# A change to a kernel

A Trainium2 kernel in raw Bass. Each change is traced through the code before it is run; then its result is given, and at the end why.

## The inputs

From the reference program:

~~~python
kernel_name = 'mk_gnn_resnorm_d4_gnn_r64_39b743'
~~~

The reference program's inputs, by name, type and shape:

~~~text
x: float32 [50000, 128]
src: int32 [25000]
dst: int32 [25000]
edge_weight: float32 [25000]
edge_weight1: float32 [25000, 1]
L0_gnn_W_edge: float32 [257, 128]
L0_gnn_b_edge: float32 [128]
L0_gnn_W_node: float32 [256, 128]
L0_gnn_b_node: float32 [128]
L1_gnn_q_w0: float32 [128, 128]
L1_gnn_q_b0: float32 [128]
L1_gnn_k_w0: float32 [128, 128]
L1_gnn_k_b0: float32 [128]
L1_gnn_v_w0: float32 [128, 128]
L1_gnn_v_b0: float32 [128]
L1_gnn_s_w0: float32 [128, 128]
L1_gnn_s_b0: float32 [128]
L1_gnn_q_w1: float32 [128, 128]
L1_gnn_q_b1: float32 [128]
L1_gnn_k_w1: float32 [128, 128]
L1_gnn_k_b1: float32 [128]
L1_gnn_v_w1: float32 [128, 128]
L1_gnn_v_b1: float32 [128]
L1_gnn_s_w1: float32 [128, 128]
L1_gnn_s_b1: float32 [128]
L2_gnn_W_l: float32 [128, 128]
L2_gnn_b_l: float32 [128]
L2_gnn_W_r: float32 [128, 128]
L2_gnn_b_r: float32 [128]
L2_gnn_W_e: float32 [1, 128]
L2_gnn_att: float32 [4, 32]
L2_gnn_bias: float32 [128]
L2_gnn_ln_w: float32 [128]
L2_gnn_ln_b: float32 [128]
L3_gnn_W: float32 [128, 128]
~~~

## The kernel

This version passes the check below. Parts that the changes do not touch are left out, as marked.

~~~python
from contextlib import ExitStack
import concourse.bass as bass
from concourse import mybir
from concourse.alu_op_type import AluOpType as ALU
F32 = mybir.dt.float32
BF16 = mybir.dt.bfloat16
I32 = mybir.dt.int32
U8 = mybir.dt.uint8
ACT = mybir.ActivationFunctionType
AX_X = mybir.AxisListType.X
P = 128
NODES, EDGES = 50000, 25000
TILE = 512
STEPS = 49
# ... lines 15 to 17 left out
COLS = EDGE_ROWS // P
HALF = COLS // 2
FAR = float(2 ** 100)
# ... lines 21 to 35 left out
class Step:
    def __init__(self, i, c):
        self.i, self.c = i, c
    def tile(self, lag):
        t = Tile(self.i, self.c - lag)
        return None if isinstance(t.n, int) and not 0 <= t.n < STEPS else t
    def group(self, lag):
        g = Tile(self.i, self.c - lag)
        if isinstance(g.n, int) and not 0 <= g.n <= STEPS:
            return None, 0, 0
        return g, (0 if self.tile(lag) else 2), (3 if self.tile(lag + 1) else 2)
def run_steps(lag, step):
    for c in range(STEPS + lag):
        step(Step(0, c))
def tiles_in_slot(s, slots=2):
    return (STEPS + slots - 1 - s) // slots
def wait(eng, sem, value):
    if not (isinstance(value, int) and value <= 0):
        eng.wait_ge(sem, value)
# ... lines 55 to 72 left out
def setup(nc, io, h):
    with ExitStack() as ctx:
        ctx.enter_context(nc.cleanup_on_exit())
        sem = lambda name: nc.alloc_semaphore("i_" + name)
# ... lines 77 to 80 left out
        here, prior = sb("here", [HALF, 2 * P], I32), sb("prior", [HALF, 2 * P], I32)
        goes_here, far_here = sb("goes_here", [HALF, 2 * P], U8), sb("far_here", [HALF, 2 * P], BF16)
        ew1, ewsum = sb("ew1", [P, COLS]), sb("ewsum", [P, 1])
# ... lines 84 to 119 left out
        def _(sp):
# ... lines 121 to 134 left out
            for n in range(STEPS):
                if n == src_slots:
                    sp.wait_ge(masks_stored, 32)
                    sp.dma_start(h.cont[:, :], h.cont_flat.to_broadcast([P, EDGE_ROWS])).then_inc(conts_landed, 16)
# ... lines 139 to 159 left out
        def _(dve):
            links = [0]
            def link(ins):
                links[0] += 1
                ins.then_inc(chain, 1)
                dve.wait_ge(chain, links[0])
            nc.vector.memset(h.w_edge_row[:, :], 0.0)
            nc.vector.memset(h.w_e_row[:, :], 0.0).then_inc(rows_zero, 1)
# ... lines 168 to 184 left out
            nc.vector.tensor_scalar(far_here[:, :], goes_here[:, :], -1.0, FAR, ALU.add, ALU.mult).then_inc(masks_ready, 1)
# ... lines 186 to 226 left out
            nc.vector.tensor_reduce(ewsum[:, :], ew1[:, :], AX_X, ALU.add).then_inc(sum_ready, 1)
            dve.wait_ge(place_ready, STEPS)
# ... lines 229 to 262 left out
            link(nc.vector.scalar_tensor_tensor(out=h.b_self[:, :], in0=rowm[:, 0:1], scalar=h.col("w_e"),
                                                in1=h.blr[:, :], op0=ALU.mult, op1=ALU.add))
# ... lines 265 to 334 left out
        def _(pool):
# ... lines 336 to 339 left out
            for k in range(4 * (EARLY_TILES + ROW_SLOTS)):
                wait(pool, hit_ready, k - 4 * (EARLY_TILES + ROW_SLOTS) + STEPS)
# ... lines 342 to 359 left out
def free_of_stores(eng, t, g, a, b, node_stored, edge_stored):
    if a == 0:
        wait(eng, node_stored[g.slot], 16 * g.half)
    if b == 3:
        e = Tile(g.i, g.c - 1)
        wait(eng, edge_stored[e.slot], 16 * e.half)
def store_group(sp, g, a, b, t, table, xo, out_ready, node_stored, edge_stored):
# ... lines 367 to 369 left out
    if a == 0:
        sp.dma_start(node_rows(table, g.n), xo[:, g.slot, 0:2, :]).then_inc(node_stored[g.slot], 16)
    if b == 3:
        e = Tile(g.i, g.c - 1)
        sp.dma_start(edge_rows(table, e.n), by_row(xo[:, g.slot, 2, :])).then_inc(edge_stored[e.slot], 16)
def all_stored(sp, node_stored, edge_stored):
    for s in range(2):
        sp.wait_ge(node_stored[s], 16 * tiles_in_slot(s))
        sp.wait_ge(edge_stored[s], 16 * tiles_in_slot(s))
# ... lines 379 to 383 left out
def dst_rows_by(n):
    early = 4 * EARLY_TILES
    return min(4 * STEPS, early + -(-(4 * STEPS - early) * n // (STEPS - ROW_SLOTS)))
# ... lines 387 to 391 left out
def layer0(nc, io, h):
    with ExitStack() as ctx:
        ctx.enter_context(nc.cleanup_on_exit())
        sem = lambda name: nc.alloc_semaphore("e_" + name)
        sb = lambda name, shape, dt=F32: ctx.enter_context(nc.sbuf_tensor(name, shape, dt))
        ps = lambda name, banks: ctx.enter_context(nc.psum_tensor(name, [P, banks, TILE], F32))
        x0, x1 = io["x0"], io["x1"]
        edge_slots, cen_slots = 3, 3
        edgeT = sb("edgeT", [P, edge_slots, 2, TILE])
        xn, nodeT = sb("xn", [P, 2, 2, TILE]), sb("nodeT", [P, 2, 2, TILE])
        erow = sb("erow", [P, 2, TILE])
# ... lines 403 to 407 left out
        psT, psZ, psY, psE = ps("psT", 2), ps("psZ", 1), ps("psY", 3), ps("psE", 2)
        node_landed, erow_landed, node_stored, edge_stored, xb_stored = [
            [sem(f"{n}{s}") for s in range(2)] for n in (
                "node_landed", "erow_landed", "node_stored", "edge_stored", "xb_stored")]
        (e_turned, n_turned, e_kept, n_kept, erow_zero, z_ready, z01_ready, msg_ready, red_ready, yn_ready, ye_ready,
         y01_ready, lr_ready, te_ready, tn_ready, ee_ready, en_ready, ce_ready, cn_ready, sq_ready, var_ready,
         lnv_ready, rstd_ready, out_ready, xb_ready, masked, last_landed) = map(sem, (
             "e_turned", "n_turned", "e_kept", "n_kept", "erow_zero", "z_ready", "z01_ready", "msg_ready", "red_ready",
# ... lines 416 to 420 left out
        def _(pool):
            def step(t):
                n = t.tile(0).n
                pool.wait_ge(e_turned, n + 1)
                soon = n + ROW_SLOTS
                if soon < STEPS:
                    pool.wait_ge(h.xs0_landed[soon % ROW_SLOTS], 64 * (soon // ROW_SLOTS))
                    for j in range(4):
                        gather_src(pool, io, h, 4 * soon + j)
                for k in range(dst_rows_by(n), dst_rows_by(n + 1)):
                    pool.wait_ge(h.xd0_landed[k // 4 % EARLY_TILES], 64 * (k // 4 // EARLY_TILES))
                    gather_dst(pool, io, h, k)
            run_steps(0, step)
        @block.sync
        def _(sp):
# ... lines 436 to 439 left out
            def step(t):
                now, (g, a, b) = t.tile(0), t.group(4)
                if now:
                    s = now.slot
                    wait(sp, n_turned, now.n - 1)
                    sp.dma_start(xn[:, s, :, :], node_rows(x0, now.n)).then_inc(node_landed[s], 16)
                    wait(sp, z_ready, now.n - 1)
                    sp.dma_start(erow[0:1, s, :], io["ew"][:, bass.ds(now.n * TILE, TILE)]).then_inc(erow_landed[s], 16)
                store_group(sp, g, a, b, t, x1, xo, out_ready, node_stored, edge_stored)
                if g and a == 0:
                    sp.wait_ge(xb_ready, g.n + 1)
                    sp.dma_start(node_rows(io["x1b"], g.n), xb[:, g.slot, :, :]).then_inc(xb_stored[g.slot], 16)
            run_steps(5, step)
            all_stored(sp, node_stored, edge_stored)
# ... lines 454 to 457 left out
        def _(pe):
# ... lines 459 to 473 left out
            def step(t):
                soon, now, last, old = t.tile(-1), t.tile(0), t.tile(1), t.tile(2)
                if now:
# ... lines 477 to 484 left out
                    pe.wait_ge(erow_landed[now.slot], 16 * (now.half + 1))
                    wait(pe, ce_ready, now.n - 2)
                    wait(pe, msg_ready, now.n)
                    nc.tensor.matmul(psZ[:, 0, :], h.w["w_src"][:, :], edgeT[:, e, 1, :], start=True, stop=False)
                    nc.tensor.matmul(psZ[:, 0, :], h.w["w_dst"][:, :], edgeT[:, e, 0, :], start=False, stop=False)
                    nc.tensor.matmul(psZ[:, 0, :], h.w_edge_row[:, :], erow[:, now.slot, :],
                                     start=False, stop=True).then_inc(z_ready, 1)
# ... lines 492 to 506 left out
                if old:
                    pe.wait_ge(te_ready, old.n + 1)
                    wait(pe, msg_ready, old.n + 3 if now else STEPS)
                    centred(psZ[:, 0, :], tT[:, 2, :]).then_inc(ee_ready, 1)
                if last:
                    pe.wait_ge(red_ready, last.n + 1)
                    wait(pe, lr_ready, last.n + 1)
                    nc.tensor.matmul(psY[:, 2, :], h.w["w_node"][:, :], edgeT[:, last.at(edge_slots), 0, :],
# ... lines 515 to 517 left out
            run_steps(2, step)
        @block.scalar
        def _(act):
            nc.scalar.preload_act_table_set(LN_EXP)
            def keep_edges(e):
                act.wait_ge(e_turned, e.n + 1)
                wait(act, te_ready, e.n - edge_slots + 1)
                nc.scalar.activation(edgeT[:, e.at(edge_slots), :, :], psT[:, :, :], ACT.Copy).then_inc(e_kept, 1)
            def step(t):
# ... lines 527 to 542 left out
                if now:
                    act.wait_ge(z_ready, now.n + 1)
                    wait(act, msg_ready, now.n)
                    nc.scalar.activation(z01[:, :], psZ[:, 0, :], ACT.Identity, bias=h.x01b_edge[:, :],
# ... lines 547 to 556 left out
                if old:
                    act.wait_ge(ee_ready, old.n + 1)
                    nc.scalar.activation(cen[:, g.at(cen_slots), 2, :], psZ[:, 0, :], ACT.Copy).then_inc(ce_ready, 1)
# ... lines 560 to 567 left out
            run_steps(4, step)
        @block.vector
        def _(dve):
            nc.vector.memset(erow[:, :, :], 0.0).then_inc(erow_zero, 1)
            def step(t):
                now, last, old = t.tile(0), t.tile(1), t.tile(2)
                (g, a, b), (g2, a2, b2), (g3, a3, b3) = t.group(1), t.group(2), t.group(3)
                if g:
# ... lines 576 to 578 left out
                    nc.vector.scalar_tensor_tensor(out=lr[:, a:b, :], in0=psY[:, a:b, :], scalar=h.col("b_node"),
# ... lines 580 to 585 left out
                if old:
                    wait(dve, ee_ready, old.n)
                    nc.vector.tensor_tensor(tT[:, 2, :], lr[:, 2, :], edgeT[:, old.at(edge_slots), 0, :],
                                            ALU.add).then_inc(te_ready, 1)
                if now:
# ... lines 591 to 593 left out
                    nc.vector.scalar_tensor_tensor(out=msg[:, :], in0=psZ[:, 0, :], scalar=h.col("b_edge"),
# ... lines 595 to 602 left out
                if g3:
                    dve.wait_ge(rstd_ready, g3.n + 1)
                    e = Tile(g3.i, g3.c - 1)
                    if a3 == 0:
                        wait(dve, node_stored[g3.slot], 16 * g3.half)
                    if b3 == 3:
                        wait(dve, edge_stored[e.slot], 16 * e.half)
# ... lines 610 to 613 left out
                    scale = rstd[:, g3.slot, 4 * a3:4 * b3].rearrange("p (b o) -> p b o", o=1).to_broadcast(
# ... lines 615 to 618 left out
                    if a3 == 0:
# ... lines 620 to 622 left out
                        nc.vector.tensor_tensor(wide(xb[:, g3.slot, :, :]), wide(xo[:, g3.slot, 0:2, :]),
                                                h.s_b1c[:, :].rearrange("p (o f) -> p o f", o=1).to_broadcast([P, 8, P]),
                                                ALU.add).then_inc(xb_ready, 1)
            run_steps(4, step)
# ... lines 627 to 642 left out
def conv(nc, io, h, layer):
    with ExitStack() as ctx:
        ctx.enter_context(nc.cleanup_on_exit())
        tag = f"c{layer}_"
        sem = lambda name: nc.alloc_semaphore(tag + name)
# ... lines 648 to 654 left out
        b_q, b_k, b_v = h.col(f"q_b{layer}"), h.col(f"k_b{layer}"), h.b_vs[:, layer:layer + 1]
# ... lines 656 to 661 left out
        last_rows, last_T = (sb("last_rows", [STEPS, P]), sb("last_T", [P, STEPS])) if spread else (None, None)
# ... lines 663 to 676 left out
        far_landed, src_landed, dst_landed, node_landed, x1n_landed, x1e_landed, node_stored, edge_stored = [
            [sem(f"{n}{s}") for s in range(2)] for n in
            ("far_landed", "src_landed", "dst_landed", "node_landed", "x1n_landed", "x1e_landed", "node_stored",
             "edge_stored")]
# ... lines 681 to 692 left out
        def _(pool):
# ... lines 694 to 697 left out
            def step(t):
                now = t.tile(0)
                if spread:
                    gather_rows(nc, pool, h, now, table, xs, src_landed, turned)
                else:
                    gather_pair(nc, pool, h, now, table, xs, xd, src_landed, dst_landed, turned, 4)
            run_steps(0, step)
        @block.sync
        def _(sp):
            def load_dst(e):
# ... lines 708 to 710 left out
                sp.dma_start(goes_on[:, s, 0:TILE - 1], h.cont_flat[:, here].to_broadcast([P, TILE - 1])
                             ).then_inc(on_landed[s], 16)
            def step(t):
                now, last, (g, a, b) = t.tile(0), t.tile(1), t.group(2)
                soon = t.tile(-1)
                if spread and now and isinstance(now.n, int) and now.n == 0:
                    load_dst(now)
                if spread and now and soon:
                    load_dst(soon)
                if now:
                    s = now.slot
                    wait(sp, turned, per_tile * (now.n - 1))
                    sp.dma_start(xn[:, s, :, :], node_rows(table, now.n)).then_inc(node_landed[s], 16)
                    if not layer:
                        here = bass.ds(now.n * TILE, TILE)
                        wait(sp, m_ready, now.n - 1)
                        sp.dma_start(h.far[:, here], io["far"][:, here].to_broadcast([P, TILE])
                                     ).then_inc(far_landed[s], 16)
                if layer:
                    u0 = t.group(0)[0]
                    if u0:
                        wait(sp, pren_ready, 2 * u0.n - 2)
                        sp.sem_inc(starts_sp, 1)
                        wait(sp, pree_ready, u0.n - 2)
                        sp.sem_inc(starts_sp, 1)
                    if now:
                        sp.dma_start(x1r[:, u0.slot, 0:2, :], node_rows(io["x1b"], now.n)).then_inc(x1n_landed[now.slot], 16)
                    if last:
                        sp.dma_start(by_row(x1r[:, u0.slot, 2, :]),
                                     edge_rows(io["x1"], last.n)).then_inc(x1e_landed[last.slot], 16)
                if layer:
                    store_group(sp, g, a, b, t, result, xo, out_ready, node_stored, edge_stored)
                    return
                if last:
                    sp.wait_ge(out_ready, last.n + 1)
                    sp.dma_start(node_rows(result, last.n), xo[:, last.slot, 0:2, :]).then_inc(node_stored[last.slot], 16)
                old = t.tile(3)
                if old:
                    sp.wait_ge(oute_ready, old.n + 1)
                    sp.dma_start(edge_rows(result, old.n), by_row(xe[:, old.slot, :])).then_inc(edge_stored[old.slot], 16)
            run_steps(3, step)
            all_stored(sp, node_stored, edge_stored)
        @block.tensor
        def _(pe):
# ... lines 755 to 786 left out
            def values(now):
# ... lines 788 to 793 left out
            def step_spread(t):
                now, old, soon = t.tile(0), t.tile(2), t.tile(-1)
                if now:
                    s = now.slot
                    if isinstance(now.n, int) and now.n == 0:
                        pe.wait_ge(last_landed, 16)
                        nc.tensor.transpose(psA[:, 0:STEPS], last_rows[:, :], h.w["ident"][0:STEPS, 0:STEPS]
# ... lines 801 to 808 left out
                if now:
# ... lines 810 to 818 left out
                    values(now)
                    own_rows(now, 1)
                    alike(now)
            def step(t):
                now, last = t.tile(0), t.tile(1)
                if now:
                    s = now.slot
                    turn(0, now, xs[:, s, :], src_landed[s], 64 * (now.half + 1))
                    turn(1, now, xd[:, s, :], dst_landed[s], 64 * (now.half + 1))
                    pe.wait_ge(turned_sb, 4 * now.n + 2)
                    wait(pe, kq_ready, now.n)
                    nc.tensor.matmul(psQ[:, :], w_q[:, :], xdT[:, s, :], start=True, stop=True).then_inc(q_ready, 1)
                    turn(2, now, xn[:, s, 0, :], node_landed[s], 16 * (now.half + 1))
                    turn(3, now, xn[:, s, 1, :], node_landed[s], 16 * (now.half + 1))
                    pe.wait_ge(q_sb, now.n + 1)
                    nc.tensor.matmul(psQ[:, :], w_k[:, :], xsT[:, s, :], start=True, stop=True).then_inc(k_ready, 1)
                    values(now)
                    own_rows(now, 0)
                    own_rows(now, 1)
                    alike(now)
                if last:
                    edge_products(last)
            run_steps(2 if spread else 1, step_spread if spread else step)
        @block.scalar
        def _(act):
# ... lines 844 to 848 left out
            def keep_edges(last):
                act.wait_ge(ee_ready, last.n + 1)
                wait(act, edge_stored[last.slot], 16 * last.half)
                nc.scalar.activation(xe[:, last.slot, :], psE[2][:, :], ACT.Relu).then_inc(oute_ready, 1)
            def scale_rows(t, g, a, b, first, end):
                act.wait_ge(rstd_ready, g.n + 1)
                free_of_stores(act, t, g, a, b, node_stored, edge_stored)
# ... lines 856 to 860 left out
            def step(t):
# ... lines 862 to 916 left out
                if now and not layer:
                    act.wait_ge(pren_ready, 2 * now.n + 2)
                    wait(act, node_stored[s], 16 * now.half)
                    nc.scalar.activation(xo[:, s, 0:2, :], pre[:, s, 0:2, :], ACT.Relu).then_inc(out_ready, 1)
            run_steps(2, step)
        @block.vector
        def _(dve):
# ... lines 924 to 932 left out
            if spread:
                dve.wait_ge(last_turned, 1)
                nc.vector.tensor_copy(last_T[:, :], psA[:, 0:STEPS]).then_inc(last_kept, 1)
# ... lines 936 to 947 left out
            def step(t):
                now, last, (g, a, b) = t.tile(0), t.tile(1), t.group(1)
                if last:
# ... lines 951 to 954 left out
                    if not layer:
                        dve.wait_ge(far_landed[s], 16 * (last.half + 1))
# ... lines 957 to 1007 left out
                if now and not layer:
                    wait(dve, out_ready, now.n - 1)
                    for k in range(2):
                        dve.wait_ge(en_ready, 2 * now.n + 1 + k)
                        nc.vector.tensor_tensor(by_row(pre[:, now.slot, k, :]), by_row(psE[k][:, :]),
                                                s_bias[:, :].rearrange("p (o f) -> p o f", o=1).to_broadcast([P, 4, P]),
# ... lines 1014 to 1020 left out
            run_steps(2 if layer else 1, step)
def is_tile(n):
    return 0 <= n < STEPS
def layer2(nc, io, h):
    with ExitStack() as ctx:
        ctx.enter_context(nc.cleanup_on_exit())
        sem = lambda name: nc.alloc_semaphore("g_" + name)
        sb = lambda name, shape, dt=F32: ctx.enter_context(nc.sbuf_tensor("g_" + name, shape, dt))
        ps = lambda name, banks: ctx.enter_context(nc.psum_tensor("g_" + name, [P, banks, TILE], F32))
        table = io["x2"]
        lag, ring, runs = 11, 12, 7
        heads, chunks, chunk = 4, 32, 112
        ends = lag + STEPS + 3
# ... lines 1034 to 1037 left out
        edgeT, nodeT = sb("edgeT", [P, 2, 2, TILE]), sb("nodeT", [P, 2, 2, TILE])
        xn, x2e = sb("xn", [P, 4, 2, TILE]), sb("x2e", [P, 4, TILE])
        erow = sb("erow", [P, 2, TILE])
        att_a, att_s = sb("att_a", [P, 36]), sb("att_s", [P, 36])
        values = sb("values", [P, ring, 2, TILE])
# ... lines 1043 to 1054 left out
        reach_row = sb("reach_row", [1, runs, heads, chunks + 1])
# ... lines 1056 to 1062 left out
        d_row, d_in = sb("d_row", [1, 2, heads, chunks + 1]), sb("d_in", [1, heads, chunks + 1])
        m_line, d_line = sb("m_line", [1, P]), sb("d_line", [1, P])
        psT, psP, psZ, psU, psA = ps("psT", 2), ps("psP", 2), ps("psZ", 2), ps("psU", 1), ps("psA", 1)
        src_landed, dst_landed, erow_landed, alike_stored, share_landed = [[sem(f"{n}{s}") for s in range(2)] for n in (
# ... lines 1067 to 1080 stand in the diff
             "pre1n_ready", "pre1e_ready", "sq1_ready", "var1_ready", "lnv1_ready", "rstd1_ready", "n1_ready",
             "n1n_turned", "n1e_turned", "affn_ready", "affe_ready", "fn_ready", "fe_ready", "pre2n_ready",
             "pre2e_ready", "sq2_ready", "var2_ready", "lnv2_ready", "rstd2_ready", "x3_ready", "x4_ready", "x4a_ready",
             "top_done", "m_rows", "m_lined", "m_cols", "args_ready", "exps_ready", "sums_done", "d_rows", "d_lined",
# ... lines 1085 to 1090 left out
        def _(pool):
            def step(t):
                now = t.tile(0)
                s = now.slot
                wait(pool, src_landed[s], 64 * now.half)
                wait(pool, dst_landed[s], 64 * now.half)
                wait(pool, e_turned, now.n - 1)
                for k, columns, landed in ((0, h.dst_row, dst_landed), (1, h.src_row, src_landed)):
# ... lines 1099 to 1105 stand in the diff
                sp.dma_start(far[chunks * k:chunks * (k + 1), :, :],
# ... lines 1107 to 1114 stand in the diff
                    load_weights(c + 1)
                e = c + 1 - lag
                if is_tile(e):
                    s, k = divmod(e, runs)
                    sp.wait_ge(shares_stored, 16 * (s + 1))
                    wait(sp, agg_ready, e - 1)
                    for head in range(heads):
                        sp.dma_start(share[chunks * head:chunks * (head + 1), e % 2, :, :],
                                     shares[s, :, head:head + 1, k * TILE:(k + 1) * TILE].rearrange("i o n -> o i n")
                                     .to_broadcast([chunks, 3, TILE])).then_inc(share_landed[e % 2], 16)
                if is_tile(e):
# ... lines 1126 to 1129 left out
                if is_tile(c - 1):
# ... lines 1131 to 1136 left out
                if s is not None:
# ... lines 1138 to 1140 left out
                    sp.dma_start(packed[:, :, :], by_chunk(logits, s)).then_inc(packed_landed, 16)
                e3 = c - 3 - lag
                if is_tile(e3):
                    sp.wait_ge(x3_ready, e3 + 1)
                    sp.dma_start(node_rows(io["x3"], e3), x3o[:, 0:2, :]).then_inc(node_stored, 16)
                    sp.dma_start(edge_rows(io["x3"], e3), by_row(x3o[:, 2, :])).then_inc(edge_stored, 16)
                    sp.wait_ge(x4_ready, e3 + 1)
                    sp.wait_ge(x4a_ready, e3 + 1)
                    sp.dma_start(node_rows(io["out"], e3), x4o[:, :, :]).then_inc(out_stored, 16)
                s = run_at(c, runs + 2)
                if s is not None:
                    sp.wait_ge(shares_ready, s + 1)
                    sp.dma_start(by_chunk(shares, s), expo[:, :, :]).then_inc(shares_stored, 16)
            sp.wait_ge(node_stored, 16 * STEPS)
            sp.wait_ge(edge_stored, 16 * STEPS)
            sp.wait_ge(out_stored, 16 * STEPS)
        @block.tensor
        def _(pe):
# ... lines 1159 to 1178 left out
            pe.wait_ge(att_ready, 1)
            pe.wait_ge(reach_kept, runs)
            turn_edges(0)
            for c in range(ends):
                now, last = is_tile(c), is_tile(c - 1)
                e0, e1, e2 = c - lag, c - 1 - lag, c - 2 - lag
                if now:
# ... lines 1186 to 1188 left out
                    nc.tensor.matmul(psZ[:, 0, :], h.w["w_l"][:, :], edgeT[:, c % 2, 1, :], start=True, stop=True)
                    nc.tensor.matmul(psZ[:, 1, :], h.w["w_l"][:, :], edgeT[:, c % 2, 0, :],
                                     start=True, stop=True).then_inc(v_ready, 1)
                if last:
# ... lines 1193 to 1200 left out
                    nc.tensor.matmul(psA[0:36, 0, :], att_s[:, :], zsl[:, :], start=False, stop=True).then_inc(a_ready, 1)
                if is_tile(e0):
                    pe.wait_ge(node_landed[e0 % 4], 16 * (e0 // 4 + 1))
                    wait(pe, e_kept, min(c + 1, STEPS))
# ... lines 1205 to 1207 left out
                if is_tile(e1):
# ... lines 1209 to 1216 left out
                if s is not None:
                    pe.wait_ge(top_done, s + 1)
                    pe.wait_ge(a_kept, min(c, STEPS))
                    rows_of(psA[:, 0, :], [m_here[:, chunk - 1:chunk]]).then_inc(m_rows, 1)
                s = run_at(c, runs + 2)
                if s is not None:
                    pe.wait_ge(sums_done, s + 1)
                    pe.wait_ge(a_kept, min(c, STEPS))
                    rows_of(psA[:, 0, :], [c_here[:, chunk - 1:chunk], d_here[:, chunk - 1:chunk]]).then_inc(d_rows, 1)
                if is_tile(e2):
                    pe.wait_ge(n1_ready, e2 + 1)
                    pe.wait_ge(n_kept, min(e0 + 1, STEPS))
                    for k in range(2):
                        ins = turned_rows(psT[:, k, :], n1[:, k, :])
                    ins.then_inc(n1n_turned, 1)
                    pe.wait_ge(pre1e_ready, min(e1 + 1, STEPS))
# ... lines 1233 to 1242 stand in the diff
                if s is not None:
                    pe.wait_ge(m_lined, s + 1)
                    nc.tensor.matmul(psA[:, 0, P:P + 1], m_line[:, :], ones[:, :], start=True, stop=True).then_inc(m_cols, 1)
                s = run_at(c, runs + 2)
# ... lines 1247 to 1250 left out
                if is_tile(e2):
                    pe.wait_ge(affn_ready, e2 + 1)
                    pe.wait_ge(pre1n_ready, min(e1 + 1, STEPS))
# ... lines 1254 to 1258 left out
                if is_tile(c + 1):
# ... lines 1260 to 1263 left out
                if is_tile(e0):
# ... lines 1265 to 1272 left out
        def _(act):
            nc.scalar.preload_act_table_set(LN_EXP)
            def keep_edges(n):
                act.wait_ge(e_turned, n + 1)
                wait(act, zs_ready, n - 1)
                nc.scalar.activation(edgeT[:, n % 2, :, :], psT[:, :, :], ACT.Copy).then_inc(e_kept, 1)
            act.wait_ge(far_landed, 16 * heads)
            keep_edges(0)
            for c in range(ends):
                now, last = is_tile(c), is_tile(c - 1)
                e0, e1, e2, e3 = (c - k - lag for k in range(4))
                if is_tile(e1):
# ... lines 1285 to 1288 left out
                if is_tile(e1):
                    act.wait_ge(agg_ready, e1 + 1)
                    wait(act, fe_ready, e1 - 1)
                    nc.scalar.activation(ge[:, :], agg[:, e1 % 2, :], ACT.Gelu, bias=h.col("g_bias")).then_inc(ge_ready, 1)
                if is_tile(e0):
# ... lines 1294 to 1296 left out
                if now:
                    act.wait_ge(v_ready, c + 1)
                    wait(act, agg_ready, c - ring + 1)
                    nc.scalar.activation(values[:, c % ring, :, :], psZ[:, :, :], ACT.Identity,
                                         bias=h.col("b_l")).then_inc(v_kept, 1)
# ... lines 1302 to 1305 left out
                if is_tile(e1):
                    nc.scalar.preload_act_table_set(LN_EXP)
                if is_tile(e3):
# ... lines 1309 to 1319 left out
                if is_tile(e2):
                    act.wait_ge(n1n_turned, e2 + 1)
                    wait(act, en_ready, min(e1 + 1, STEPS))
                    nc.scalar.activation(affT[:, 0:2, :], psT[:, :, :], ACT.Identity, bias=h.col("ln_b"),
                                         scale=h.col("ln_w")).then_inc(affn_ready, 1)
                    act.wait_ge(n1e_turned, e2 + 1)
                    wait(act, ee_ready, min(e1 + 1, STEPS))
                    nc.scalar.activation(affT[:, 2, :], psU[:, 0, :], ACT.Identity, bias=h.col("ln_b"),
                                         scale=h.col("ln_w")).then_inc(affe_ready, 1)
                if is_tile(e1):
# ... lines 1330 to 1333 left out
                if is_tile(e3):
                    act.wait_ge(rstd2_ready, e3 + 1)
                    wait(act, out_stored, 16 * e3)
# ... lines 1337 to 1340 left out
                if now:
                    act.wait_ge(zs_ready, c + 1)
                    wait(act, zsl_ready, c)
                    nc.scalar.activation(low[:, :], psZ[:, 1, :], ACT.Identity, bias=h.x2b_self[:, :],
# ... lines 1345 to 1349 left out
                if is_tile(c + 1):
                    keep_edges(c + 1)
                if is_tile(e1):
# ... lines 1353 to 1359 left out
                if is_tile(e2):
                    act.wait_ge(pre2n_ready, e2 + 1)
                    act.wait_ge(pre2e_ready, e2 + 1)
                    act.wait_ge(var1_ready, min(e2 + 2, STEPS))
                    nc.scalar.activation(sq2[:, :, :], pre2[:, :, :], ACT.Square).then_inc(sq2_ready, 1)
        @block.vector
        def _(dve):
            links = [0]
            def link(ins):
                links[0] += 1
                ins.then_inc(chain, 1)
                dve.wait_ge(chain, links[0])
            def scaled(dst, src, factors, blocks, ready):
                scale = factors.rearrange("p (b o) -> p b o", o=1).to_broadcast([P, 4 * blocks, P])
# ... lines 1374 to 1380 left out
            def running_maximum(s):
                dve.wait_ge(packed_landed, 16 * (s + 1))
                wait(dve, exps_ready, s)
                link(nc.vector.scalar_tensor_tensor(out=own[:, :], in0=far_at(s), scalar=FAR, in1=packed[:, 1, :],
# ... lines 1385 to 1387 left out
                nc.vector.tensor_tensor_scan(m_here[:, :], far_at(s), top[:, :], -FAR, ALU.add,
                                             ALU.max).then_inc(top_done, 1)
            def maximum_between_chunks(s):
# ... lines 1391 to 1394 left out
                link(nc.vector.tensor_tensor_scan(flat(m_in[:, :, :]), flat(reach_row[:, s, :, :]), flat(m_row[:, :, :]),
                                                  -FAR, ALU.add, ALU.max))
# ... lines 1397 to 1399 left out
            def exponents(s):
                dve.wait_ge(m_cols, s + 1)
                wait(dve, shares_stored, 16 * s)
# ... lines 1403 to 1427 left out
            def weights(s):
# ... lines 1429 to 1431 left out
                                                    in1=d_here[:, :], op0=ALU.mult, op1=ALU.add))
                link(nc.vector.tensor_scalar(den[:, :], den[:, :], DEN_EPS, None, ALU.add))
                link(nc.vector.reciprocal(rden[:, :], den[:, 1:chunk + 1]))
                link(nc.vector.tensor_tensor(expo[:, 0, :], expo[:, 0, :], den[:, 0:chunk], ALU.mult))
                nc.vector.tensor_tensor(expo[:, :, :], expo[:, :, :],
                                        rden[:, :].rearrange("p (o j) -> p o j", o=1).to_broadcast([P, 3, chunk]),
                                        ALU.mult).then_inc(shares_ready, 1)
            nc.vector.memset(att_a[:, :], 0.0)
            nc.vector.memset(att_s[:, :], 0.0)
            nc.vector.memset(zeros[:, :], 0.0)
            nc.vector.memset(ones[:, :], 1.0)
# ... lines 1443 to 1450 stand in the diff
            dve.wait_ge(far_landed, 16 * heads)
            for s in range(runs):
                nc.vector.tensor_tensor_scan(reach[:, s, :], far_at(s), zeros[:, :], 0.0, ALU.add,
                                             ALU.min).then_inc(reach_ready, 1)
            dve.wait_ge(reach_turned, 1)
            for s in range(runs):
                nc.vector.tensor_copy(reach_row[:, s, :, 1:chunks + 1],
# ... lines 1458 to 1460 left out
            for c in range(ends):
                now = is_tile(c)
                e0, e1, e2, e3 = (c - k - lag for k in range(4))
                if is_tile(e2):
# ... lines 1465 to 1468 left out
                if is_tile(e3):
# ... lines 1470 to 1478 left out
                if is_tile(e0):
                    v = values[:, e0 % ring, :, :]
# ... lines 1481 to 1489 left out
                if is_tile(e1):
# ... lines 1491 to 1506 left out
                if is_tile(e3):
                    dve.wait_ge(rstd2_ready, e3 + 1)
                    wait(dve, node_stored, 16 * e3)
                    wait(dve, edge_stored, 16 * e3)
                    scaled(x3o[:, :, :], pre2[:, :, :], rstd2[:, 8:20], 3, x3_ready)
                    wait(dve, out_stored, 16 * e3)
                    scaled(x4o[:, 1:2, :], pre2[:, 1:2, :], rstd2[:, 4:8], 1, x4_ready)
                if is_tile(e1):
# ... lines 1515 to 1523 left out
                if is_tile(e2):
                    wait(dve, x3_ready, e2)
                    wait(dve, x4_ready, e2)
                    wait(dve, x4a_ready, e2)
                    wait(dve, sq2_ready, e2)
                    dve.wait_ge(fn_ready, e2 + 1)
                    nc.vector.tensor_tensor(pre2[:, 0:2, :], psP[:, :, :], xn[:, e2 % 4, :, :],
# ... lines 1531 to 1539 stand in the diff
                    nc.vector.scalar_tensor_tensor(out=zsl[:, :], in0=psZ[:, 1, :], scalar=h.b_self[:, :],
                                                   in1=low[:, :], op0=ALU.add, op1=ALU.max).then_inc(zsl_ready, 1)
                    dve.wait_ge(z_added, c + 1)
                    nc.vector.scalar_tensor_tensor(out=zl[:, :], in0=z[:, :], scalar=0.2, in1=z[:, :],
                                                   op0=ALU.mult, op1=ALU.max).then_inc(zl_ready, 1)
                if is_tile(e2):
# ... lines 1546 to 1548 left out
def layer3(nc, io, h):
    with ExitStack() as ctx:
        ctx.enter_context(nc.cleanup_on_exit())
        sem = lambda name: nc.alloc_semaphore("f_" + name)
# ... lines 1553 to 1572 left out
        def _(pool):
            def step(t):
                now, old = t.tile(0), t.tile(out_lag)
                if now:
                    s = now.at(in_slots)
                    wait(pool, src_landed[s], 64 * now.turn(in_slots))
                    wait(pool, turned, now.n - in_slots + 1)
                    for j in range(4):
                        pool.indirect_dma_start(out=quarters(xs[:, s, :])[j], out_offset=None, in_=table,
                                                in_offset=edge_index(h.src_row, now.n, j)).then_inc(src_landed[s], 16)
                if old:
                    s = old.at(out_slots)
                    wait(pool, scattered[s], 64 * old.turn(out_slots))
                    pool.wait_ge(out_ready, old.n + 1)
                    for j in range(4):
                        pool.indirect_dma_start(out=io["out"], out_offset=edge_index(h.end_i, old.n, j),
                                                in_=quarters(xo[:, s, :])[j],
                                                in_offset=None, bounds_check=NODE_ROWS - 1,
                                                oob_is_err=False).then_inc(scattered[s], 16)
            run_steps(out_lag, step)
# ... lines 1593 to 1595 left out
        def _(sp):
            def step(t):
                now = t.tile(0)
                s = now.at(in_slots)
                wait(sp, pre_ready, now.n - in_slots + 1)
                sp.dma_start(by_row(x3r[:, s, :]), edge_rows(table, now.n)).then_inc(x3_landed[s], 16)
                wait(sp, red_ready, now.n - in_slots + 1)
                sp.dma_start(cont[:, s, :], h.cont_flat[:, bass.ds(now.n * TILE, TILE)].to_broadcast([P, TILE])
                             ).then_inc(cont_landed[s], 16)
            run_steps(0, step)
        @block.tensor
        def _(pe):
            def step(t):
                now, last, old = t.tile(0), t.tile(1), t.tile(2)
                if old:
                    pe.wait_ge(relu_ready, old.n + 1)
                    wait(pe, pre_ready, old.n - 1)
                    for o, x in zip(quarters(psE[old.slot]), quarters(reluT[:, old.slot, :])):
                        ins = nc.tensor.matmul(o, x, h.w["center"][:, :], start=True, stop=True)
                    ins.then_inc(e_ready, 1)
                if last:
                    pe.wait_ge(red_ready, last.n + 1)
                    wait(pe, relu_ready, last.n - 1)
                    nc.tensor.matmul(psY[last.slot][:, :], h.w["w3t"][:, :], red[:, last.slot, :],
                                     start=True, stop=True).then_inc(y_ready, 1)
                if now:
                    s = now.at(in_slots)
                    pe.wait_ge(src_landed[s], 64 * (now.turn(in_slots) + 1))
                    wait(pe, red_ready, now.n - 1)
                    for o, x in zip(quarters(psT[now.slot]), quarters(xs[:, s, :])):
                        ins = nc.tensor.transpose(o, x, h.w["ident"][:, :])
                    ins.then_inc(turned, 1)
            run_steps(2, step)
        @block.scalar
        def _(act):
            nc.scalar.preload_act_table_set(LN_EXP)
            def step(t):
                last, old, oldest = t.tile(1), t.tile(2), t.tile(3)
                if last:
                    act.wait_ge(y_ready, last.n + 1)
                    wait(act, e_ready, last.n - 1)
                    nc.scalar.activation(reluT[:, last.slot, :], psY[last.slot][:, :], ACT.Relu).then_inc(relu_ready, 1)
                if oldest:
                    act.wait_ge(var_ready, oldest.n + 1)
                    wait(act, rstd_ready, oldest.n)
                    nc.scalar.activation(lnv[:, :], var[:, :], ACT.Ln, bias=h.eps[:, :],
                                         scale=1.0 / P).then_inc(lnv_ready, 1)
                    act.wait_ge(lnv_ready, oldest.n + 1)
                    wait(act, out_ready, oldest.n)
                    nc.scalar.activation(rstd[:, :], lnv[:, :], ACT.Exp, scale=-0.5).then_inc(rstd_ready, 1)
                if old:
                    act.wait_ge(pre_ready, old.n + 1)
                    wait(act, var_ready, old.n)
                    nc.scalar.activation(sq[:, :], pre[:, old.slot, :], ACT.Square).then_inc(sq_ready, 1)
            run_steps(3, step)
        @block.vector
        def _(dve):
            def step(t):
                now, old, oldest = t.tile(0), t.tile(2), t.tile(3)
                if oldest:
                    dve.wait_ge(sq_ready, oldest.n + 1)
                    wait(dve, rstd_ready, oldest.n)
                    nc.vector.tensor_reduce(var[:, :], by_row(sq[:, :]), AX_X, ALU.add).then_inc(var_ready, 1)
                if old:
                    s = old.at(in_slots)
                    dve.wait_ge(e_ready, old.n + 1)
                    dve.wait_ge(x3_landed[s], 16 * (old.turn(in_slots) + 1))
                    wait(dve, out_ready, old.n - 1)
                    nc.vector.scalar_tensor_tensor(out=pre[:, old.slot, :], in0=x3r[:, s, :], scalar=2.0,
                                                   in1=psE[old.slot][:, :], op0=ALU.mult,
                                                   op1=ALU.add).then_inc(pre_ready, 1)
                if oldest:
                    s = oldest.at(out_slots)
                    dve.wait_ge(rstd_ready, oldest.n + 1)
                    wait(dve, scattered[s], 64 * oldest.turn(out_slots))
                    scale = rstd[:, :].rearrange("p (b o) -> p b o", o=1).to_broadcast([P, 4, P])
                    nc.vector.tensor_tensor(by_row(xo[:, s, :]), by_row(pre[:, oldest.slot, :]), scale,
                                            ALU.mult).then_inc(out_ready, 1)
                if now:
                    s = now.at(in_slots)
                    dve.wait_ge(turned, now.n + 1)
                    dve.wait_ge(cont_landed[s], 16 * (now.turn(in_slots) + 1))
                    wait(dve, y_ready, now.n - 1)
                    wait(dve, red_ready, now.n)
                    first = 0.0 if isinstance(now.n, int) and now.n == 0 else red[:, 1 - now.slot, TILE - 1:TILE]
                    nc.vector.tensor_tensor_scan(red[:, now.slot, :], cont[:, s, :], psT[now.slot][:, :],
                                                 first, ALU.mult, ALU.add).then_inc(red_ready, 1)
            run_steps(3, step)
def build(nc, io):
    with ExitStack() as ctx:
# ... lines 1686 to 1689 left out
        h.col = lambda name: h.cols[:, names_of_columns().index(name):names_of_columns().index(name) + 1]
# ... lines 1691 to 1695 left out
        h.w_edge_row, h.w_e_row = square("w_edge_row"), square("w_e_row")
# ... lines 1697 to 1703 left out
        h.ends, h.last_row = sb("ends", [P, COLS]), sb("last_row", [STEPS, 4], I32)
# ... lines 1705 to 1722 left out
def layout(inputs):
# ... lines 1724 to 1739 left out
    out = {
# ... lines 1741 to 1747 left out
        "ew1": padded(a["edge_weight1"], 0).reshape(1, -1),
# ... lines 1749 to 1751 left out
        "w_l": a["L2_gnn_W_l"], "w_r": a["L2_gnn_W_r"], "w_e_row": a["L2_gnn_W_e"],
# ... lines 1753 to 1758 left out
        "b_l": a["L2_gnn_b_l"], "b_r": a["L2_gnn_b_r"], "w_e": a["L2_gnn_W_e"], "att": a["L2_gnn_att"],
# ... lines 1760 to 1769 left out
    io = {n: nc.dram_tensor(f"in_{n}", s, t, kind="ExternalInput").ap() for n, (s, t) in shapes.items()}
    for name in ("x1", "h1", "x2", "x3"):
        io[name] = nc.dram_tensor(f"table_{name}", (TABLE_ROWS, P), F32, kind=kinds or "Internal").ap()
# ... lines 1773 to 1784 left out
~~~

## The check

Each version is built for the chip and then run in the instruction-level simulator with its race detector on. The run must end, and the outputs must be finite and agree with the reference within bounds. A version can fail by a data race, a semaphore race, a deadlock, NaN or inf, wrong values, a read of memory that it has not written, or a refusal by the build. The simulator fills memory that was never written with NaN and refuses most reads of bytes that still belong to an earlier tile.

## Change 1, to the kernel above

~~~diff
--- before.py
+++ after.py
@@ -1067,14 +1067,14 @@
             "src_landed", "dst_landed", "erow_landed", "alike_stored", "share_landed")]
         node_landed, x2e_landed = [[sem(f"{n}{s}") for s in range(4)] for n in ("node_landed", "x2e_landed")]
         run_stored = [sem(f"run_stored{s}") for s in range(2)]
-        (far_landed, packed_landed, shares_stored, node_stored, edge_stored, out_stored, chain, zero_ready, att_ready,
+        (factored, term_ready, far_landed, packed_landed, shares_stored, node_stored, edge_stored, out_stored, chain, zero_ready, att_ready,
          reach_ready, reach_turned, reach_kept, e_turned, n_turned, e_kept, n_kept, v_ready, v_kept, z_ready, z_added, zs_ready, low_ready,
          zl_ready, zsl_ready, a_ready, a_kept, weighed, summed, agg_ready, y_ready, gn_ready, ge_ready, en_ready,
          ee_ready, pre1n_ready, pre1e_ready, sq1_ready, var1_ready, lnv1_ready, rstd1_ready, n1_ready, n1n_turned,
          n1e_turned, affn_ready, affe_ready, fn_ready, fe_ready, pre2n_ready, pre2e_ready, sq2_ready, var2_ready,
          lnv2_ready, rstd2_ready, x3_ready, x4_ready, x4a_ready, top_done, m_rows, m_lined, m_cols, args_ready, exps_ready,
          sums_done, d_rows, d_lined, d_cols, shares_ready) = map(sem, (
-             "far_landed", "packed_landed", "shares_stored", "node_stored", "edge_stored", "out_stored", "chain",
+             "factored", "term_ready", "far_landed", "packed_landed", "shares_stored", "node_stored", "edge_stored", "out_stored", "chain",
              "zero_ready", "att_ready", "reach_ready", "reach_turned", "reach_kept", "e_turned", "n_turned", "e_kept", "n_kept",
              "v_ready", "v_kept", "z_ready", "z_added", "zs_ready", "low_ready", "zl_ready", "zsl_ready", "a_ready", "a_kept",
              "weighed", "summed", "agg_ready", "y_ready", "gn_ready", "ge_ready", "en_ready", "ee_ready",
@@ -1099,7 +1099,19 @@
                     for j in range(4):
                         pool.indirect_dma_start(out=quarters(xd_xs[:, s, k, :])[j], out_offset=None, in_=table,
                                                 in_offset=edge_index(columns, now.n, j)).then_inc(landed[s], 16)
-            run_steps(0, step)
+            def add_weights(n):
+                pool.wait_ge(erow_landed[n % 2], 16 * (n // 2 + 1))
+                nc.gpsimd.tensor_scalar(erow[:, n % 2, :], erow[:, n % 2, :], h.col("w_e"), h.col("b_r"), ALU.mult,
+                                        ALU.add).then_inc(factored, 1)
+                pool.wait_ge(factored, n + 1)
+                pool.wait_ge(v_kept, n + 1)
+                nc.gpsimd.tensor_tensor(erow[:, n % 2, :], erow[:, n % 2, :], values[:, n % ring, 0, :],
+                                        ALU.add).then_inc(term_ready, 1)
+            for n in range(STEPS + 1):
+                if is_tile(n):
+                    step(Step(0, n))
+                if is_tile(n - 1):
+                    add_weights(n - 1)
         @block.sync
         def _(sp):
             for k in range(heads):
@@ -1107,8 +1119,9 @@
                              io["far"].rearrange("o (s c j) -> (o c) s j", s=runs, c=chunks)).then_inc(far_landed, 16)
             sp.wait_ge(zero_ready, 1)
             def load_weights(n):
-                wait(sp, z_ready, n - 1)
-                sp.dma_start(erow[0:1, n % 2, :], io["ew1"][:, n * TILE:(n + 1) * TILE]).then_inc(erow_landed[n % 2], 16)
+                wait(sp, z_added, n - 1)
+                sp.dma_start(erow[:, n % 2, :], io["ew1"][:, n * TILE:(n + 1) * TILE]
+                             .to_broadcast([P, TILE])).then_inc(erow_landed[n % 2], 16)
             load_weights(0)
             for c in range(ends):
                 if is_tile(c + 1):
@@ -1233,10 +1246,8 @@
                     turned_rows(psU[:, 0, :], n1[:, 2, :]).then_inc(n1e_turned, 1)
                 if now:
                     pe.wait_ge(v_kept, c + 1)
-                    pe.wait_ge(erow_landed[c % 2], 16 * (c // 2 + 1))
-                    nc.tensor.matmul(psZ[:, 0, :], h.w["w_r"][:, :], edgeT[:, c % 2, 0, :], start=True, stop=False)
-                    nc.tensor.matmul(psZ[:, 0, :], h.w_e_row[:, :], erow[:, c % 2, :],
-                                     start=False, stop=True).then_inc(z_ready, 1)
+                    nc.tensor.matmul(psZ[:, 0, :], h.w["w_r"][:, :], edgeT[:, c % 2, 0, :],
+                                     start=True, stop=True).then_inc(z_ready, 1)
                     nc.tensor.matmul(psZ[:, 1, :], h.w_lr[:, :], edgeT[:, c % 2, 0, :],
                                      start=True, stop=True).then_inc(zs_ready, 1)
                 s = run_at(c, runs + 1)
@@ -1443,8 +1454,6 @@
             nc.vector.memset(m_row[:, :, :], -FAR)
             nc.vector.memset(d_row[:, :, :, :], 0.0)
             nc.vector.memset(reach_row[:, :, :, :], -FAR)
-            link(nc.vector.memset(erow[:, :, :], 0.0))
-            link(nc.vector.memset(erow[32:33, :, :], 1.0))
             every_head = h.att_m[:, :].rearrange("p (h f) -> p h f", h=heads)[:, :, 0]
             nc.vector.tensor_copy(att_a[:, 0:heads], every_head).then_inc(zero_ready, 1)
             nc.vector.tensor_copy(att_s[:, 32:32 + heads], every_head).then_inc(att_ready, 1)
@@ -1531,9 +1540,9 @@
                                             ALU.add).then_inc(pre2n_ready, 1)
                 if now:
                     dve.wait_ge(z_ready, c + 1)
-                    dve.wait_ge(v_kept, c + 1)
+                    dve.wait_ge(term_ready, c + 1)
                     wait(dve, zl_ready, c)
-                    nc.vector.tensor_tensor(z[:, :], psZ[:, 0, :], values[:, c % ring, 0, :],
+                    nc.vector.tensor_tensor(z[:, :], psZ[:, 0, :], erow[:, c % 2, :],
                                             ALU.add).then_inc(z_added, 1)
                     dve.wait_ge(low_ready, c + 1)
                     wait(dve, a_ready, c)
~~~

### Trace

1. Hunks in order.
 - Names: two semaphores, `factored` and `term_ready`, placed first in both the tuple and the string list.
 - Pool: `add_weights(n)` writes `erow[:, n % 2, :]` twice, reads `values[:, n % ring, 0, :]`, waits `erow_landed`, `factored`, `v_kept`, and increments `factored`, `term_ready`. The gather loop is merged with it, one tile ahead.
 - Sync: `load_weights` fills all 128 partitions of `erow` by broadcast and waits `z_added` in place of `z_ready`.
 - Tensor: the `w_e_row` matmul into `psZ[:, 0, :]` and the `erow_landed` wait go. The `w_r` matmul becomes start=True, stop=True.
 - Vector prologue: two `link(nc.vector.memset(erow...))` lines go.
 - Vector loop: `z` adds `erow[:, c % 2, :]` and waits `term_ready` in place of `v_kept`.

2. Names and arithmetic. Both lists gain the same two names in the same leading position, so the map stays aligned. The old second matmul used the row of `w_e_row` that met the edge weight, and a row of ones at partition 32 that suits `b_r`. The lines loading `w_e_row` are left out. The new form computes ew*w_e + b_r + values per partition. `h.col("w_e")` is already used in setup. `"b_r"` appears in the layout list next to `"b_l"`, which is used through `h.col`; the list of column names itself is left out. Both scalars are [P, 1] float32. The arithmetic closes as far as it is printed.

3. Legality on Pool. `erow` and `values` are both made by `sb(...)`, default float32. No PSUM operand reaches `nc.gpsimd`. The Trainium skill's PSUM page forbids PSUM to GpSimd, and `psZ` is read only by Vector here. SBUF size is unchanged, because `erow` keeps [P, 2, TILE].

4. `erow` life, tile 0. Sync writes slot 0 and `erow_landed[0]` reaches 16. Pool waits 16*(0+1) = 16 and scales in place, giving `factored` = 1. It waits 1 and `v_kept` >= 1, then adds in place, giving `term_ready` = 1. Vector waits 1 and reads slot 0; `z_added` = 1.
 Tile 2 reuses slot 0: `load_weights(2)` waits `z_added` >= 1, the end of the only later reader of tile 0. Pool waits `erow_landed[0]` >= 32.
 Tile 48: `load_weights(48)` waits `z_added` >= 47, which covers tile 46 in slot 0. The Pool wait is 16*25 = 400, and tiles 0, 2, ..., 48 make 25 loads.
 Can two loads in flight fill one count? The second load on a slot is issued only after `z_added`, which follows Pool's full wait on the first, so no.
 Every partition that Pool reads is now written by the broadcast, so dropping the zero fill leaves nothing unwritten.

5. `values` life. Pool reads slot n % 12 for tile n. ScalarE rewrites it at c = n + 12 after `wait(act, agg_ready, c - ring + 1)`, i.e. `agg_ready` >= n + 1. Aggregation of tile n is in Vector's iteration n + 11, behind that queue's `term_ready` wait for tile n. The read is ordered before the rewrite.

6. Can the merged Pool loop starve the gathers? At n = 1 it issues `step(1)`, then `add_weights(0)`, which needs `v_kept` >= 1. Of the tiles, that needs only tile 0, turned, projected and kept. Tile 1, wanted by PE at the end of iteration 0, is already issued. At n = 20, `step(20)` precedes `add_weights(19)`, which needs `v_kept` >= 20; ScalarE then needs `agg_ready` >= 8, from Vector's iteration 18. That iteration needs `term_ready` >= 19, given by Pool at n = 19. At n = 49 only `add_weights(48)` runs. Sync's wait for `z_added` >= c at iteration c concerns tile c - 1, whose `erow` load was issued earlier, as were the shares that Vector's iteration c - 1 waits for. No printed cycle appears.

7. PSUM. With one matmul, start=True overwrites `psZ[:, 0, :]` and `z_ready` rises on its completion. The second matmul goes to bank 1. Closed.

8. The removed `link` lines. `link` does `ins.then_inc(chain, 1)` and `dve.wait_ge(chain, links[0])`. So each removed line was also a wait of Vector on its own completion. `links[0]` counts calls, so the later chain counts shift together and no value becomes unreachable. What did the wait cover beside `erow`? The prologue after the change is:
 - `memset(att_a[:, :], 0.0)`, `memset(att_s[:, :], 0.0)`, `memset(zeros...)`, `memset(ones...)`
 - `memset(m_row...)`, `memset(d_row...)`, `memset(reach_row...)`
 - `tensor_copy(att_a[:, 0:heads], every_head)`, `tensor_copy(att_s[:, 32:32 + heads], every_head)`
 - `dve.wait_ge(far_landed, 16 * heads)`, then scans reading `zeros[:, :]`.

9. Is the full memset of `att_a` ordered before the copy into its columns 0 to 3? Before, the wait on `chain` stood between them, and in the old queue it followed every memset. Now no wait on Vector stands between the two writes, and the memset increments nothing. The same holds for `att_s`, columns 32 to 35. These are write-after-write pairs over the same bytes. Queue order gives issue order. The Trainium skill's VectorE page says the DRAIN is not a data-visibility fence and measures stale same-engine reads with no semaphore; one intervening operation removed the measured cases on silicon. That does not supply an ordering edge to a race detector.

10. Is `zeros` ordered before the scan? The only wait between them is `far_landed` >= 64. Its increments come from Sync DMAs issued before `sp.wait_ge(zero_ready, 1)`, and nothing printed makes them depend on Vector's memset. This read-after-write has lost its edge too.

11. Does this kernel treat same-engine pairs as needing waits? `wait(dve, red_ready, now.n)` in `layer3` guards Vector's read of its own `red`. `wait(dve, out_ready, old.n - 1)` guards even a write over `pre` that Vector itself read. `act.wait_ge(lnv_ready, oldest.n + 1)` guards ScalarE's own value. The code waits at each such hazard, which fits a detector that takes program order alone as no order. `m_row`, `d_row` and `reach_row` are next touched far later, behind waits such as `reach_turned`, likely downstream of `reach_ready`; the PE lines between are left out. They add nothing needed.

12. Weighing. The new Pool path closes: its riskiest access is the in-place add into `erow`, closed by `pool.wait_ge(factored, n + 1)` and `wait(sp, z_added, n - 1)`. The removed chain waits leave the `att_a` and `att_s` writes unordered at the very start of `layer2`, and the read of `zeros` after them. These exist on every schedule and are met before the first tile. The expected first failure is a data race on Vector, most likely memset of `att_a` against the copy into it. The remaining doubt is whether the detector flags pairs on one in-order engine.

Verdict before the run: it fails with a data race (chance of passing: 12 in 100).

### Result

The version failed with a data race.

~~~text
RaceCondition: Single-core race (core 0)
WRITE(g_att_a) without proper synchronization with prior op WRITE(g_att_a) which is DVE instruction #2034, but this WRITE is only synchronized with DVE instructions through #2033.
Prior Instruction I-35717 : DVE Memset out=[dt.float32@g_att_a_set:[[36, 128], [1, 36]]] mode=Const constant=0 
Current Instruction I-35724 : DVE TensorCopy out=[dt.float32@g_att_a_set:[[36, 128], [1, 4]]] in=[dt.float32@att_m_set:[[128, 128], [32, 4]]]  update:S[g_zero_ready]++1
~~~

## Trying a fix

Step 9 found this: I-35717 (#2034) is the full `att_a` memset and I-35724 the copy into columns 0 to 3, synchronized only through #2033. Linking the last memset, `reach_row`, restores one `chain` wait behind all seven, also covering `att_s` and step 10's `zeros`.

~~~diff
--- before.py
+++ after.py
@@ -1454,5 +1454,5 @@
             nc.vector.memset(m_row[:, :, :], -FAR)
             nc.vector.memset(d_row[:, :, :, :], 0.0)
-            nc.vector.memset(reach_row[:, :, :, :], -FAR)
+            link(nc.vector.memset(reach_row[:, :, :, :], -FAR))
             every_head = h.att_m[:, :].rearrange("p (h f) -> p h f", h=heads)[:, :, 0]
             nc.vector.tensor_copy(att_a[:, 0:heads], every_head).then_inc(zero_ready, 1)
~~~

The wait on `chain` now stands after every prologue memset and before both copies and the scans, as the old `erow` links did. `links[0]` counts the extra call, so later targets follow. The new Pool and `erow` waits close in the trace. What remains is a second fault behind the first, in left-out lines: a wait on `z_added` that PE needs before reusing `psZ`, or different contents in `w_e_row`. Chance of passing: 86 in 100.

The patched version passed the check.

The run confirms that one `chain` wait behind `reach_row` is enough for the check; the patched version was not run on a chip. The patch cures the fault and keeps the Pool path whole. It adds one wait of Vector on its own last fill, before both copies. A `link` on the `ones` memset would also stand behind `att_a`, `att_s` and `zeros`; it was not run. The forecast's doubts about `z_added` and `w_e_row` rested on left-out lines.

## Why change 1 failed

The deciding rule comes from the message: Vector's queue order alone does not order two Vector writes to the same bytes. What protected the copies and the scans before the change was the completion wait inside each deleted `link` call, taken after all the earlier memsets.

Harm on a chip is unclear. The Trainium skill's VectorE page measures stale same-engine reads when no semaphore intervenes, and says one intervening operation removed them. Here six memsets stand between the two writes.

The trace in hindsight. The prediction before the run was right. Steps 8 and 9 decided it, and they hold. Step 11 inferred from the code's habits that the detector takes queue order as no order; for two Vector writes the message settles that doubt. The lost edges for `att_s` in step 9 and for `zeros` in step 10 were not reported by the run, which stopped at the first pair; in the patched version the linked `reach_row` memset stands before the copies and the scans. Step 3's clause that `psZ` is read only by Vector holds for the changed lines alone: ScalarE also reads `psZ`, into `values` and `low`. No PSUM operand reaches Pool, so the step's conclusion stands. Step 2 rested on the left-out column names for `h.col("b_r")`, step 11 on left-out PE lines for `reach_turned`. The pass of the patched version supports the new Pool path in steps 4 to 6, for the simulator only.

To carry over. When a change removes a wait, alone or inside a helper call, list every earlier instruction whose completion the wait covered, and check that something else still orders each later conflicting access to those bytes.
